# A change to a kernel

A Trainium2 kernel in Tile for eight cores. Each change is traced through the code before it is run; then its result is given, and at the end why.

## The inputs

From the reference program:

~~~python
kernel_name = 'mk_adj_preln_d2_adj_512_aa432c'
def setup_float32(seed: int = 0):
    np.random.seed(seed)
    _w = jnp.asarray
    def _rec_inputs():
        import jax
        import jax.numpy as jnp
        _gk = jax.random.key(0)
        x = -0.0003929 + 0.9999 * jax.random.normal(jax.random.fold_in(_gk, 1), (32, 512, 512), jnp.float32)
        _w = (1.0 + jnp.arange(512, dtype=jnp.float32)) ** -0.5
        _w = _w / _w.mean()
        _pij = jnp.clip(0.03125 * _w[:, None] * _w[None, :], 0.0, 1.0)
        _a = jax.random.uniform(jax.random.fold_in(_gk, 2), (32, 512, 512)) < _pij
        _a = jnp.logical_or(_a, jnp.eye(512, dtype=bool))
        _af = _a.astype(jnp.float32)
        _af = _af * jax.random.uniform(jax.random.fold_in(_gk, 3), (32, 512, 512), jnp.float32, 0.05, 1)
        adj = _af
        _nm = jnp.ones((32, 512), dtype=bool)
        nodemask = jnp.where(_nm, 1.0, 0.0).astype(jnp.float32)
        return x, adj, nodemask
    x, adj, nodemask = _rec_inputs()
    def _L0_gnn_setup():
        import jax, jax.numpy as jnp
        import numpy as np
        EPS = 1e-06
        key = jax.random.key(0)
        k1, k2, k3 = jax.random.split(key, 3)
        B, N, F, O = (8, 4096, 512, 512)
        x = jax.random.normal(k1, (B, N, F), dtype=jnp.float32)
        adj = jax.random.uniform(k2, (B, N, N), dtype=jnp.float32)
        W = jax.random.normal(k3, (O, 2 * F), dtype=jnp.float32) * (1.0 / np.sqrt(2 * F))
        return {'x': x, 'adj': adj, 'W': W}
    _L0_gnn_all = _L0_gnn_setup()
    _L0_gnn_in = {k: v for k, v in _L0_gnn_all.items() if k in ('W', )}
    del _L0_gnn_all
    def _L1_gnn_setup():
        import jax, jax.numpy as jnp
        import numpy as np
        B, N, IN_DIM, ATT_DIM = (2, 8192, 512, 512)
        key = jax.random.key(0)
        k1, k2, k3, k4 = jax.random.split(key, 4)
        X = jax.random.normal(k1, (B, N, IN_DIM), dtype=jnp.float32)
        adj = jax.random.uniform(k2, (B, N, N), dtype=jnp.float32)
        mask = jnp.ones((B, N), dtype=jnp.float32)
        Wqk = jax.random.normal(k3, (IN_DIM, 2 * ATT_DIM), dtype=jnp.float32) / np.sqrt(IN_DIM)
        Wv = jax.random.normal(k4, (IN_DIM, IN_DIM), dtype=jnp.float32) / np.sqrt(IN_DIM)
        return {'X': X, 'adj': adj, 'mask': mask, 'Wqk': Wqk, 'Wv': Wv}
    _L1_gnn_all = _L1_gnn_setup()
    _L1_gnn_in = {k: v for k, v in _L1_gnn_all.items() if k in ('Wqk', 'Wv', )}
    del _L1_gnn_all
    return {
        "x": x,
        "adj": adj,
        "nodemask": nodemask,
        "L0_gnn_W": _L0_gnn_in["W"],
        "L1_gnn_Wqk": _L1_gnn_in["Wqk"],
        "L1_gnn_Wv": _L1_gnn_in["Wv"],
    }
def setup_inputs():
    return {k: jnp.asarray(v).astype(jnp.bfloat16) for k, v in setup_float32(0).items()}
~~~

## The kernel

This version passes the check below.

~~~python
from concourse import bass, mybir
from concourse.masks import make_identity
from concourse.libnrt import PhysicalAddress, get_dma_mask_from_physical
from concourse.replica_groups import logical_to_physical_core_id
BF = mybir.dt.bfloat16
F32 = mybir.dt.float32
ACTF = mybir.ActivationFunctionType
ALU = mybir.AluOpType
NB = 4
C = 4
P = 128
N = 512
KB = 1024
ALL = ("core_a", "core_b", "hbm")
def input_shard_spec():
    return {
        "x": (ALL, None, None),
        "adj": (ALL, None, None),
        "nodemask": (ALL, None),
    }
def _sender_masks(arm):
    base = arm.logical - arm.logical % 8
    root = logical_to_physical_core_id(base)
    masks = [get_dma_mask_from_physical(logical_to_physical_core_id(base + r), root) for r in range(8)]
    return PhysicalAddress.from_phys(root), masks
def kernel(tc, ins, outs):
    from contextlib import ExitStack
    with ExitStack() as ctx:
        _kernel(ctx, tc, ins, outs[0])
def _kernel(ctx, tc, ins, out):
    nc = tc.nc
    x, adj, nodemask = ins["x"], ins["adj"], ins["nodemask"]
    w0, wqk, wv = ins["L0_gnn_W"], ins["L1_gnn_Wqk"], ins["L1_gnn_Wv"]
    inv_scale = float(N) ** -0.5
    const = ctx.enter_context(tc.sbuf_pool(name="const", bufs=1))
    keep = ctx.enter_context(tc.sbuf_pool(name="keep", bufs=1))
    big = ctx.enter_context(tc.sbuf_pool(name="big", bufs=1))
    sm = ctx.enter_context(tc.sbuf_pool(name="sm", bufs=2))
    psum = ctx.enter_context(tc.psum_pool(name="ps", bufs=7))
    psmall = ctx.enter_context(tc.psum_pool(name="pss", bufs=1))
    pid = nc.sync.partition_id()
    is0 = pid == 0
    is0a = nc.scalar.partition_id() == 0
    Z = 56 * KB
    def early(shape, name, kb):
        return big.tile(shape, BF, name=name, offset=Z + kb * KB)
    w0t = early([P, 2 * C, N], "w0t", 0)
    wqkt = early([P, 2 * C, N], "wqkt", 8)
    xs = [early([P, C, N], f"x{b}", 16 + 4 * b) for b in range(NB)]
    ats = [keep.tile([P, C, N], BF, name=f"at{b}") for b in range(NB)]
    x1s = [keep.tile([P, C, N], BF, name=f"x1_{b}") for b in range(NB)]
    h1s = [keep.tile([P, C, N], BF, name=f"h1_{b}") for b in range(NB)]
    h1ts = [keep.tile([P, C * C, P], BF, name=f"h1t{b}") for b in range(NB)]
    wvs = const.tile([P, C, N], BF, name="wvs")
    m = const.tile([P, C, N], BF, name="m")
    maskr = const.tile([NB * C, P], BF, name="maskr")
    maskc = const.tile([P, NB * C], F32, name="maskc")
    nmask = const.tile([P, NB * C], F32, name="nmask")
    epsc = const.tile([P, 1], F32, name="epsc")
    nc.vector.memset(epsc[:], 1e-5)
    def dma_t(out_ap, in_ap):
        nc.sync.dma_start_transpose(out=out_ap, in_=in_ap)
    def rows_of(t, b):
        return t[b].rearrange("(c p) f -> p c f", p=P)
    def load_x(b):
        nc.sync.dma_start(out=xs[b][:], in_=rows_of(x, b))
    def load_adj(b):
        nc.sync.dma_start(out=h1s[b][:], in_=rows_of(adj, b))
    for c in (0, 2):
        nc.scalar.dma_start(out=xs[0][:, c : c + 2, :], in_=rows_of(x, 0)[:, c : c + 2, :])
    nc.scalar.preload_act_table_set("natural_log_exp_and_others")
    for d in (0, 2):
        for k in (0, C):
            dma_t(wqkt[:, k + d : k + d + 2, :], wqk[:, (k + d) * P : (k + d + 2) * P])
    dma_t(w0t[:, C:, :], w0[:, N:])
    load_x(1)
    load_adj(1)
    dma_t(w0t[:, :C, :], w0[:, :N])
    dma_t(ats[0][:], adj[0])
    load_x(2)
    identb = const.tile([P, P], BF, name="identb")
    make_identity(nc, identb[:])
    identf = const.tile([P, P], F32, name="identf")
    make_identity(nc, identf[:])
    ones = const.tile([P, 1], BF, name="ones")
    nc.vector.memset(ones[:], 1.0)
    warm = const.tile([P, N], BF, name="warm")
    nc.vector.memset(warm[:], 0.0)
    pw = psum.tile([P, N], F32, name="pw", tag="mm")
    for _ in range(10):
        nc.tensor.matmul(pw[:], warm[:, :P], warm[:], start=True, stop=True)
    def row_stats(src, mv, chunks):
        for c in chunks:
            st = sm.tile([P, 6], F32, name="st", bufs=4)
            nc.vector.bn_stats(out=st[:], in_=src[:, c, :])
            nc.vector.bn_aggr(out=mv[:, c, :], in_=st[:])
    def center_relu(src, mv, dst, c):
        nc.vector.tensor_scalar(
            out=dst[:, c, :], in0=src[:, c, :], scalar1=mv[:, c, 0:1], scalar2=0.0, op0=ALU.subtract, op1=ALU.max
        )
    def inv_std(mv, rs):
        nc.scalar.activation(rs[:], mv[:, :, 1], ACTF.Ln, bias=epsc[:])
        nc.scalar.activation(rs[:], rs[:], ACTF.Exp, scale=-0.5)
    hts, rdegs, rs0s, rs1s = {}, {}, {}, {}
    def inv_deg(b, deg):
        rdeg = rdegs[b] = sm.tile([P, C], F32, name="rdeg")
        nc.vector.tensor_scalar(out=deg[:], in0=deg[:], scalar1=1e-6, scalar2=None, op0=ALU.max)
        nc.vector.reciprocal(rdeg[:], deg[:])
    def prep0_first(m_tail):
        h = early([P, C, N], "h0", 32)
        ht = hts[0] = early([P, C * C, P], "ht0", 40)
        mv = sm.tile([P, C, 2], F32, name="mv")
        rs = rs0s[0] = sm.tile([P, C], F32, name="rs")
        for i in range(0, C, 2):
            pt = psum.tile([P, 2 * N], BF, name="pt0", tag="mm")
            for k in (i, i + 1):
                row_stats(xs[0], mv, [k])
                center_relu(xs[0], mv, h, k)
                half = pt[:, (k - i) * N : (k - i + 1) * N]
                for f in range(C):
                    nc.tensor.transpose(half[:, f * P : (f + 1) * P], h[:, k, f * P : (f + 1) * P], identb[:])
                nc.scalar.copy(ht[:, k * C : (k + 1) * C, :], half.rearrange("p (a b) -> p a b", a=C))
        inv_std(mv, rs)
        m_tail()
    def prep0(b):
        h = early([P, C, N], f"h{b}", 32 + 4 * (b % 2))
        ht = hts[b] = early([P, C * C, P], f"ht{b}", 40 + 4 * (b % 2))
        mv = sm.tile([P, C, 2], F32, name="mv")
        rs = sm.tile([P, C], F32, name="rs")
        deg = sm.tile([P, C], F32, name="deg")
        row_stats(xs[b], mv, range(C))
        inv_std(mv, rs)
        for c in range(C):
            a = h1s[b][:, c, :]
            if b == 1:
                nc.vector.reduce_sum(out=deg[:, c : c + 1], in_=a, axis=mybir.AxisListType.X)
            else:
                nc.scalar.activation(a, a, ACTF.Copy, accum_out=deg[:, c : c + 1])
        inv_deg(b, deg)
        nc.vector.tensor_mul(rs[:], rs[:], deg[:])
        if b == 1:
            for c in range(C):
                center_relu(xs[b], mv, h, c)
                nc.vector.tensor_scalar_mul(h[:, c, :], h[:, c, :], rs[:, c : c + 1])
        else:
            nb = sm.tile([P, C], F32, name="nb")
            nc.vector.scalar_tensor_tensor(
                out=nb[:], in0=mv[:, :, 0], scalar=-1.0, in1=rs[:], op0=ALU.mult, op1=ALU.mult
            )
            for c in range(C):
                nc.scalar.activation(
                    h[:, c, :], xs[b][:, c, :], ACTF.Relu, bias=nb[:, c : c + 1], scale=rs[:, c : c + 1]
                )
        dma_t(ht[:], h[:].rearrange("p c f -> p (c f)"))
    gs = {}
    def layer0_g(b):
        ht = hts[b]
        g = gs[b] = early([P, C, N], f"g{b}", 48 + 4 * (b % 2))
        scale = rdegs[b] if b else rs0s[b]
        for i in range(C):
            pg = psum.tile([P, N], F32, name="pg", tag="mm")
            for f in range(C):
                nc.tensor.matmul(pg[:], ht[:, i * C + f, :], w0t[:, C + f, :], start=f == 0, stop=f == C - 1)
            nc.scalar.activation(g[:, i, :], pg[:], ACTF.Copy, scale=scale[:, i : i + 1])
    def layer0_first():
        at, ht, g = ats[0], hts[0], gs[0]
        x1 = x1s[0]
        for i in range(C):
            po = psum.tile([P, N], F32, name="po", tag="mm")
            for f in range(C):
                nc.tensor.matmul(po[:], ht[:, i * C + f, :], w0t[:, f, :], start=f == 0, stop=f == C - 1)
            nc.scalar.activation(x1[:, i, :], po[:], ACTF.Copy, scale=rs0s[0][:, i : i + 1])
        pd = psmall.tile([P, C], F32, name="pd", tag="small")
        for i in range(C):
            for j in range(C):
                nc.tensor.matmul(
                    pd[:, i : i + 1], at[:, j, i * P : (i + 1) * P], ones[:], start=j == 0, stop=j == C - 1
                )
        deg = sm.tile([P, C], F32, name="deg")
        nc.vector.tensor_copy(deg[:], pd[:])
        inv_deg(0, deg)
        for i in range(C):
            pa = psum.tile([P, N], F32, name="pa", tag="mm")
            for j in range(C):
                nc.tensor.matmul(
                    pa[:], at[:, j, i * P : (i + 1) * P], g[:, j, :], start=j == 0, stop=j == C - 1
                )
            y = sm.tile([P, N], F32, name="y0")
            nc.vector.scalar_tensor_tensor(
                out=y[:], in0=pa[:], scalar=rdegs[0][:, i : i + 1], in1=x1[:, i, :], op0=ALU.mult, op1=ALU.add
            )
            nc.scalar.activation(x1[:, i, :], y[:], ACTF.Relu)
            nc.gpsimd.tensor_add(x1[:, i, :], x1[:, i, :], xs[0][:, i, :])
    def layer0(b):
        at, ht, g = ats[b], hts[b], gs[b]
        for i in range(C):
            po = psum.tile([P, N], F32, name="po", tag="mm")
            for f in range(C):
                nc.tensor.matmul(po[:], ht[:, i * C + f, :], w0t[:, f, :], start=f == 0, stop=False)
            for j in range(C):
                nc.tensor.matmul(po[:], at[:, j, i * P : (i + 1) * P], g[:, j, :], start=False, stop=j == C - 1)
            y = sm.tile([P, N], BF, name="y")
            nc.scalar.activation(y[:], po[:], ACTF.Relu, scale=rdegs[b][:, i : i + 1])
            nc.vector.tensor_add(x1s[b][:, i, :], y[:], xs[b][:, i, :])
    def prep1(b):
        h1 = h1s[b]
        mv = sm.tile([P, C, 2], F32, name="mv")
        rs = rs1s[b] = const.tile([P, C], F32, name=f"rs1_{b}")
        mr = sm.tile([P, C], F32, name="mr")
        row_stats(x1s[b], mv, range(C))
        for c in range(C):
            center_relu(x1s[b], mv, h1, c)
        inv_std(mv, rs)
        nc.vector.tensor_mul(mr[:], maskc[:, b * C : (b + 1) * C], rs[:])
        dma_t(h1ts[b][:], h1[:].rearrange("p c f -> p (c f)"))
        for c in range(C):
            nc.gpsimd.tensor_scalar_mul(h1[:, c, :], h1[:, c, :], mr[:, c : c + 1])
    pqs = [psum.tile([P, N], F32, name="pq", tag="mm") for f in range(C)]
    def m_part(ds):
        for d in ds:
            for f in range(C):
                nc.tensor.matmul(
                    pqs[f][:], wqkt[:, d, f * P : (f + 1) * P], wqkt[:, C + d, :], start=d == 0, stop=d == C - 1
                )
    def m_tail():
        m_part([C - 1])
        for f in range(C):
            if f % 2:
                nc.scalar.copy(m[:, f, :], pqs[f][:])
            else:
                nc.vector.tensor_copy(m[:, f, :], pqs[f][:])
    def setup_mask():
        pm = psmall.tile([P, NB * C], BF, name="pm", tag="small")
        nc.tensor.transpose(pm[:], maskr[:], identb[0 : NB * C, 0 : NB * C])
        nc.vector.tensor_copy(maskc[:], pm[:])
        nc.vector.tensor_scalar_mul(nmask[:], maskc[:], -inv_scale)
    def send(cc, b, i, sems):
        o = os[b]
        n = len(sems)
        groups = [(1, 8)] if n == 1 else [(1, 4), (4, 8)]
        for arm in tc.SwitchCoreId([mybir.EngineType.Pool], n=128):
            root, masks = _sender_masks(arm)
            r = arm.logical % 8
            if r:
                sem = next(s for s, (lo, hi) in zip(sems, groups) if lo <= r < hi)
                cc.remote_dma(
                    recv[b][:, r - 1, i, :], o[:, i, :], remote_sem=sem, pid=root.pnc, routing_id=root.rid,
                    dma_engine_mask=masks[r],
                )
            else:
                if b + i == 0:
                    cc.wait_entry_barrier(synchronizes=[])
                for sem, (lo, hi) in zip(sems, groups):
                    cc.wait_inc(
                        sem, sum(k.bit_count() for k in masks[lo:hi]), acquire=[recv[b][:, lo - 1 : hi - 1, i, :]]
                    )
        rows = slice(i * P, (i + 1) * P)
        nc.scalar.dma_start(out=out[b, rows, :], in_=o[:, i, :], cond=is0a)
        for lo, hi in groups:
            nc.sync.dma_start(
                out=out[NB * lo + b : NB * hi : NB, rows, :].rearrange("r p f -> p r f"),
                in_=recv[b][:, lo - 1 : hi - 1, i, :],
                cond=is0,
            )
    os = {}
    def layer1(b, cc, held):
        x1, at, h1, h1t = x1s[b], ats[b], h1s[b], h1ts[b]
        nm = sm.tile([P, C], F32, name="nm")
        nc.vector.tensor_mul(nm[:], nmask[:, b * C : (b + 1) * C], rs1s[b][:])
        w = sm.tile([P, C], F32, name="w")
        pr = psmall.tile([1, N], F32, name="pr", tag="small")
        mn = sm.tile([1, 2], F32, name="mn")
        def to_row(i):
            nc.tensor.transpose(pr[:, i * P : (i + 1) * P], w[:, i : i + 1], identf[:])
        for i in range(C):
            rows = slice(i * P, (i + 1) * P)
            pt = psum.tile([P, N], F32, name="pt1", tag="mm")
            for f in range(C):
                nc.tensor.matmul(pt[:], h1t[:, i * C + f, :], m[:, f, :], start=f == 0, stop=f == C - 1)
            ts = sm.tile([P, N], F32, name="ts", tag="y0")
            nc.scalar.copy(ts[:], pt[:])
            if i:
                to_row(i - 1)
            pa = psum.tile([P, N], F32, name="pa1", tag="mm")
            for j in range(C):
                nc.tensor.matmul(pa[:], at[:, j, rows], h1[:, j, :], start=j == 0, stop=j == C - 1)
            junk = sm.tile([P, N], BF, name="junk", bufs=1)
            nc.vector.scalar_tensor_tensor(
                out=junk[:], in0=ts[:], scalar=nm[:, i : i + 1], in1=pa[:], op0=ALU.mult, op1=ALU.mult,
                accum_out=w[:, i : i + 1],
            )
        nc.vector.tensor_reduce(out=mn[:, 0:1], in_=pr[:, : (C - 1) * P], axis=mybir.AxisListType.X, op=ALU.min)
        p = sm.tile([P, C], F32, name="p")
        o = os[b] = keep.tile([P, C, N], BF, name="o", bufs=2)
        def v_part(i):
            pv = psum.tile([P, N], F32, name="pv", tag="mm")
            for f in range(C):
                nc.tensor.matmul(pv[:], h1t[:, i * C + f, :], wvs[:, f, :], start=f == 0, stop=f == C - 1)
                yield
            def finish():
                nc.vector.scalar_tensor_tensor(
                    out=o[:, i, :], in0=pv[:], scalar=p[:, i : i + 1], in1=x1[:, i, :], op0=ALU.mult, op1=ALU.add
                )
                send(cc, b, i, cc.sems[b * C + i : b * C + i + 1] if b < NB - 1 else cc.sems[b * C + 2 * i :][:2])
            finishes.append(finish)
        finishes = []
        parts = [held] if held else []
        parts += [v_part(i) for i in range(C - 1)]
        steps = (None for part in parts for _ in part)
        def run(n):
            for _ in range(n):
                next(steps)
        run(C - 1)
        to_row(C - 1)
        nc.vector.tensor_reduce(out=mn[:, 1:2], in_=pr[:, (C - 1) * P :], axis=mybir.AxisListType.X, op=ALU.min)
        mx = sm.tile([1, 1], F32, name="mx")
        nc.vector.tensor_reduce(out=mx[:], in_=mn[:], axis=mybir.AxisListType.X, op=ALU.min)
        e = sm.tile([1, N], BF, name="e", bufs=1)
        z = sm.tile([1, 1], F32, name="z")
        nc.scalar.activation(e[:], pr[:], ACTF.Exp, bias=mx[:], scale=-1.0, accum_out=z[:])
        zr = sm.tile([1, 1], BF, name="zr")
        with nc.allow_low_precision("a factor of bf16 results"):
            nc.vector.reciprocal(zr[:], z[:])
        run(6)
        pp = psmall.tile([P, C], F32, name="pp", tag="small")
        for i in range(C):
            nc.tensor.matmul(pp[:, i : i + 1], e[:, i * P : (i + 1) * P], zr[:], start=True, stop=True)
        nc.vector.tensor_mul(p[:], pp[:], rs1s[b][:])
        for _ in steps:
            pass
        for finish in finishes:
            finish()
        def last():
            yield from v_part(C - 1)
            finishes[-1]()
        return last()
    m_part(range(C - 1))
    prep0_first(m_tail)
    layer0_g(0)
    prep0(1)
    after_prep1 = tc.cur_priority
    load_adj(2)
    dma_t(ats[1][:], adj[1])
    load_x(3)
    layer0_first()
    after_first = tc.cur_priority
    load_adj(3)
    dma_t(ats[2][:], adj[2])
    nc.sync.dma_start(out=maskr[:], in_=nodemask[:, :].rearrange("b (c p) -> (b c) p", p=P))
    nc.sync.dma_start(out=wvs[:], in_=wv[:, :].rearrange("(c p) d -> p c d", p=P))
    layer0_g(1)
    with tc.high_priority(offset=tc.cur_priority - after_prep1):
        prep0(2)
    setup_mask()
    layer0(1)
    dma_t(ats[3][:], adj[3])
    layer0_g(2)
    prep1(0)
    with tc.high_priority(offset=tc.cur_priority - after_first):
        prep0(3)
    layer0(2)
    layer0_g(3)
    prep1(1)
    prep1(2)
    layer0(3)
    prep1(3)
    fence = const.tile([P, NB], BF, name="fence")
    for b in range(NB):
        nc.gpsimd.tensor_copy(fence[:, b : b + 1], h1ts[b][:, C * C - 1, P - 1 : P])
    recv = [big.tile([P, 7, C, N], BF, name=f"recv{b}", offset=28 * KB * b) for b in range(NB)]
    with tc.collective(
        replica_groups=[list(range(8))], shared_outs=[t[:] for t in recv], sems=(NB + 1) * C
    ) as cc:
        held = None
        for b in range(NB):
            held = layer1(b, cc, held)
        for _ in held:
            pass
~~~

## The check

Each version is built for the chip and then run in the instruction-level simulator with its race detector on. The run must end, and the outputs must be finite and agree with the reference within bounds. A version can fail by a data race, a semaphore race, a deadlock, NaN or inf, wrong values, a read of memory that it has not written, or a refusal by the build. The simulator fills memory that was never written with NaN and refuses most reads of bytes that still belong to an earlier tile. Tile gives a tile its slot at its first write; tiles of one tag take their slots in the order in which the code first writes them, while other ready work may be reordered; a deadlock over slots is found when the kernel is built.

## Change 1, to the kernel above

~~~diff
--- before.py
+++ after.py
@@ -11,6 +11,7 @@
 P = 128
 N = 512
 KB = 1024
+HELD = 256
 ALL = ("core_a", "core_b", "hbm")
 def input_shard_spec():
     return {
@@ -234,32 +235,35 @@
         nc.tensor.transpose(pm[:], maskr[:], identb[0 : NB * C, 0 : NB * C])
         nc.vector.tensor_copy(maskc[:], pm[:])
         nc.vector.tensor_scalar_mul(nmask[:], maskc[:], -inv_scale)
-    def send(cc, b, i, sems):
+    sems_used = [0]
+    def send(cc, b, i, cols):
         o = os[b]
-        n = len(sems)
-        groups = [(1, 8)] if n == 1 else [(1, 4), (4, 8)]
+        groups = [(1, 8)] if b < NB - 2 else [(1, 4), (4, 8)]
+        sems = cc.sems[sems_used[0] : sems_used[0] + len(groups)]
+        sem_first = sems_used[0] == 0
+        sems_used[0] += len(groups)
         for arm in tc.SwitchCoreId([mybir.EngineType.Pool], n=128):
             root, masks = _sender_masks(arm)
             r = arm.logical % 8
             if r:
                 sem = next(s for s, (lo, hi) in zip(sems, groups) if lo <= r < hi)
                 cc.remote_dma(
-                    recv[b][:, r - 1, i, :], o[:, i, :], remote_sem=sem, pid=root.pnc, routing_id=root.rid,
+                    recv[b][:, r - 1, i, cols], o[:, i, cols], remote_sem=sem, pid=root.pnc, routing_id=root.rid,
                     dma_engine_mask=masks[r],
                 )
             else:
-                if b + i == 0:
+                if sem_first:
                     cc.wait_entry_barrier(synchronizes=[])
                 for sem, (lo, hi) in zip(sems, groups):
                     cc.wait_inc(
-                        sem, sum(k.bit_count() for k in masks[lo:hi]), acquire=[recv[b][:, lo - 1 : hi - 1, i, :]]
+                        sem, sum(k.bit_count() for k in masks[lo:hi]), acquire=[recv[b][:, lo - 1 : hi - 1, i, cols]]
                     )
         rows = slice(i * P, (i + 1) * P)
-        nc.scalar.dma_start(out=out[b, rows, :], in_=o[:, i, :], cond=is0a)
+        nc.scalar.dma_start(out=out[b, rows, cols], in_=o[:, i, cols], cond=is0a)
         for lo, hi in groups:
             nc.sync.dma_start(
-                out=out[NB * lo + b : NB * hi : NB, rows, :].rearrange("r p f -> p r f"),
-                in_=recv[b][:, lo - 1 : hi - 1, i, :],
+                out=out[NB * lo + b : NB * hi : NB, rows, cols].rearrange("r p f -> p r f"),
+                in_=recv[b][:, lo - 1 : hi - 1, i, cols],
                 cond=is0,
             )
     os = {}
@@ -292,20 +296,21 @@
         nc.vector.tensor_reduce(out=mn[:, 0:1], in_=pr[:, : (C - 1) * P], axis=mybir.AxisListType.X, op=ALU.min)
         p = sm.tile([P, C], F32, name="p")
         o = os[b] = keep.tile([P, C, N], BF, name="o", bufs=2)
-        def v_part(i):
+        def v_part(i, cols=slice(0, N)):
             pv = psum.tile([P, N], F32, name="pv", tag="mm")
-            for f in range(C):
-                nc.tensor.matmul(pv[:], h1t[:, i * C + f, :], wvs[:, f, :], start=f == 0, stop=f == C - 1)
-                yield
+            pv = pv[:, : cols.stop - cols.start]
             def finish():
                 nc.vector.scalar_tensor_tensor(
-                    out=o[:, i, :], in0=pv[:], scalar=p[:, i : i + 1], in1=x1[:, i, :], op0=ALU.mult, op1=ALU.add
-                )
-                send(cc, b, i, cc.sems[b * C + i : b * C + i + 1] if b < NB - 1 else cc.sems[b * C + 2 * i :][:2])
+                    out=o[:, i, cols], in0=pv, scalar=p[:, i : i + 1], in1=x1[:, i, cols], op0=ALU.mult, op1=ALU.add
+                )
+                send(cc, b, i, cols)
             finishes.append(finish)
+            for f in range(C):
+                nc.tensor.matmul(pv, h1t[:, i * C + f, :], wvs[:, f, cols], start=f == 0, stop=f == C - 1)
+                yield
         finishes = []
-        parts = [held] if held else []
-        parts += [v_part(i) for i in range(C - 1)]
+        parts = [held[0]] if held else []
+        parts += [v_part(i) for i in range(C - 1)] + [v_part(C - 1, slice(0, HELD))]
         steps = (None for part in parts for _ in part)
         def run(n):
             for _ in range(n):
@@ -321,6 +326,9 @@
         zr = sm.tile([1, 1], BF, name="zr")
         with nc.allow_low_precision("a factor of bf16 results"):
             nc.vector.reciprocal(zr[:], z[:])
+        run(1)
+        if held:
+            held[1]()
         run(6)
         pp = psmall.tile([P, C], F32, name="pp", tag="small")
         for i in range(C):
@@ -330,10 +338,8 @@
             pass
         for finish in finishes:
             finish()
-        def last():
-            yield from v_part(C - 1)
-            finishes[-1]()
-        return last()
+        rest = v_part(C - 1, slice(HELD, N))
+        return rest, lambda: finishes[-1]()
     m_part(range(C - 1))
     prep0_first(m_tail)
     layer0_g(0)
@@ -369,10 +375,11 @@
         nc.gpsimd.tensor_copy(fence[:, b : b + 1], h1ts[b][:, C * C - 1, P - 1 : P])
     recv = [big.tile([P, 7, C, N], BF, name=f"recv{b}", offset=28 * KB * b) for b in range(NB)]
     with tc.collective(
-        replica_groups=[list(range(8))], shared_outs=[t[:] for t in recv], sems=(NB + 1) * C
+        replica_groups=[list(range(8))], shared_outs=[t[:] for t in recv], sems=6 * (C + 1)
     ) as cc:
         held = None
         for b in range(NB):
             held = layer1(b, cc, held)
-        for _ in held:
+        for _ in held[0]:
             pass
+        held[1]()
~~~

### Trace

1. The diff, hunk by hunk.
- `HELD = 256` is a new constant.
- `send(cc, b, i, cols)` now takes its semaphores from a running counter `sems_used`, splits into two groups for b = 2 and 3, and narrows `o`, `recv` and `out` to `cols`.
- `v_part(i, cols)` uses a slice of a `pv` tile (tag "mm") and appends `finish` before its matmuls. `parts` gains the first half of chunk 3.
- `run(1)` and `held[1]()` are inserted after the reciprocal.
- `last()` is replaced by a pair of a generator and a lambda.
- `sems` becomes `6 * (C + 1)`, and the tail drains `held[0]` and calls `held[1]()`.

2. Is the semaphore count right? Sends per image are chunks 0, 1, 2, the left half of 3 and the right half of 3, so five. For b = 0 and 1, `groups` has one entry: 5 + 5 = 10. For b = 2 and 3 it has two: 10 + 10 = 20. The total is 30, and `6 * (C + 1)` is 30. The first send takes `sems[0:1]`; image 0's right half, sent from layer 1, takes `[4:5]`; image 1 takes 5 to 9; image 2 starts at 10; the last send takes `[28:30]`. No slice is short and none overlaps. The Trainium skill's overview gives 256 hardware semaphores per NeuronCore, of which some are reserved; ten more are small.

3. Can different arms see different semaphores? `sems`, `sem_first` and the counter step are computed before `for arm in tc.SwitchCoreId(...)`, so all arms of one send share them. With one group, r = 1..7 all satisfy `1 <= r < 8`, and the root waits for `masks[1:8]`. With two, r = 1..3 increment the first and 4..7 the second, waited with `masks[1:4]` and `masks[4:8]`. Each semaphore has one wait and is used by one send only, so no foreign increment can satisfy a wait.

4. Does the entry barrier still come once and first? `sem_first` is true only when the counter is 0, which is the call b = 0, i = 0 from layer 0's `for finish in finishes`. The held half of image 0 is traced in layer 1, with the counter at 4. The old test `b + i == 0` selected the same single send.

5. Do the acquired bytes match those written? A sender writes `recv[b][:, r - 1, i, cols]`; the root acquires `lo - 1 : hi - 1` at the same i and cols, and the sync DMA reads that same region. For b = 2 the output rows are `6:16:4`, three rows against slots 0..2, and `18:32:4`, four rows against slots 3..6. Shapes agree. Across the sends of one image the columns 0:512 for i = 0..2, then 0:256 and 256:512 for i = 3, cover `recv[b]` exactly once, and `out` likewise. A half row is 512 bytes per partition.

6. When is the right half's `finish` registered? `rest = v_part(C - 1, slice(HELD, N))` runs none of its body. Layer b's `finishes` therefore holds four entries, for chunks 0, 1, 2 and the left half, when `for finish in finishes` runs. In layer b + 1 the first `next` allocates `pv`, appends the fifth entry to the old layer's list, and issues matmul f = 0. The lambda reads `finishes[-1]` only when called, so it gets that fifth entry. A call before the first `next` would repeat the left half; that needs the step count checked.

7. Counting steps. In layer 1, `run(C - 1)` takes three: held f = 0, 1, 2. `run(1)` takes held f = 3, which has `stop=True`, and pauses at the yield after it. `held[1]()` then reads a complete accumulation. `run(6)` takes four of chunk 0 and two of chunk 1. The remaining ten are drained after the pp matmuls. In layer 0 there is no held part: 3 + 1 + 6 = 10 of 16, so `next` never exhausts. After layer 3, `for _ in held[0]` issues all four and `held[1]()` finishes image 3.

8. Are the names in the late `finish` those of the old image? `p`, `x1`, `o`, `b`, `cols` and `pv` are closures of the earlier `layer1` call and its `v_part` call. `send` takes `o = os[b]` with the old b, which later layers do not overwrite.

9. Slots of `p` and `o`. `p` has two buffers: image b's is last read by `held[1]()` in layer b + 1, and the tile that reuses it is written in layer b + 2. `o` has `bufs=2`: `o_b` receives its right half in layer b + 1 and is sent there; `o_{b+2}` is first written by layer b + 2's finishes. In layer 2, `held[1]()` for image 1 is traced before the finishes of image 2. Reuse waits for the sends, which do not wait on the later image's compute.

10. Could the PSUM ring of seven lock? Number one layer's "mm" tiles: pt and pa pairs 0..7, held 8, v0..v3 9..12. At the pp matmuls the unfinished parts are v0 and v1; afterwards v2 and the left half join them. v3 needs the slot of tile 5, pa2, whose reader was traced earlier. Next layer's pt0 needs tile 6; pt1 (15) needs the held tile, whose finish was traced earlier; pa1 (16) needs v0, freed by its finish. `p` depends on pp, which sits in the separate small bank and only waits for `pr`'s readers. Even if five parts are pending at once they fit in seven. No cycle forms.

11. Are the half-width operands legal? The matmul writes `pv[:, :256]`, 1 KiB of one 2 KiB bank; `wvs[:, f, cols]` is also 256 wide. `start` clears the bank's bits, but no other group shares that bank, and the to_row transposes go to `pr`. The finishing Vector instruction has one PSUM tensor, `pv`, with `x1` and `p` in SBUF; the PSUM page allows one PSUM tensor input. It reads only the 256 columns written.

12. Neighbours of the inserted work. On VectorE the held finish follows the reciprocal and waits on TensorE's held f = 3, which was traced before it and needs nothing from this layer's `p`. On Pool the root's held `wait_inc` waits for senders whose matching send precedes their own later work. Non-roots wait on the root only for entry. Layer 1 issues no Pool arithmetic that could be trapped behind the root's wait. The sync DMAs keep the same order as those waits.

13. Are early `recv` arrivals over old tiles any looser? The fence copies and the barrier are untouched, and no send precedes the first one. This closes as far as the printed lines go.

14. Weighing. No fault was found. The riskiest new access is the delayed read of `pv` by `finishes[-1]()`, closed by `run(C - 1)` plus `run(1)` and by `finishes.append(finish)` ahead of the loop. Residual doubt rests on the builder's treatment of thirty collective semaphores and column-sliced remote writes, which the printed lines do not show. The forecast is a pass.

Verdict before the run: it passes the check (chance of passing: 87 in 100).

### Result

The version passed the check.

## Why change 1 passed

A near version failed with a data race:

~~~text
concourse.bass_interp.WorkerRaceCondition: Worker process crashed during simulation: 1 (exit code 1)
Worker 1 raised bass_rust.RaceCondition: Multi-core race on recv0_806: prior op issued by core 4, current op issued by core 4 (detected on core 0)
WRITE(recv0_806) without proper synchronization with prior op WRITE(recv0_806) that updates collective_3_88 to 8, but this WRITE only waited on collective_3_88 >= 0.
[cut]
~~~

From that version to this one:

~~~diff
--- before.py
+++ after.py
@@ -300,7 +300,4 @@
             pv = psum.tile([P, N], F32, name="pv", tag="mm")
             pv = pv[:, : cols.stop - cols.start]
-            for f in range(C):
-                nc.tensor.matmul(pv, h1t[:, i * C + f, :], wvs[:, f, cols], start=f == 0, stop=f == C - 1)
-                yield
             def finish():
                 nc.vector.scalar_tensor_tensor(
@@ -309,4 +306,7 @@
                 send(cc, b, i, cols)
             finishes.append(finish)
+            for f in range(C):
+                nc.tensor.matmul(pv, h1t[:, i * C + f, :], wvs[:, f, cols], start=f == 0, stop=f == C - 1)
+                yield
         finishes = []
         parts = [held[0]] if held else []
@@ -327,7 +327,8 @@
         with nc.allow_low_precision("a factor of bf16 results"):
             nc.vector.reciprocal(zr[:], z[:])
+        run(1)
         if held:
             held[1]()
-        run(7)
+        run(6)
         pp = psmall.tile([P, C], F32, name="pp", tag="small")
         for i in range(C):
~~~

The easiest place to break was `return rest, lambda: finishes[-1]()`: the lambda picks whichever entry is last when called. Here `finishes.append(finish)` stands ahead of the matmul loop, so the right half's first step registers it. `run(C - 1)` and `run(1)` then issue all four of its matmuls before `held[1]()`, so that finish reads a complete sum.

In the near version the append followed the loop and `held[1]()` came after only three steps. The right half was not registered, so `finishes[-1]` was still the left half of chunk 3. The lambda sent that half again, under a fresh semaphore, to the same bytes `recv[b][:, r - 1, 3, 0:256]`. The message shows core 4 writing `recv0_806` twice with the second write waiting only for `collective_3_88 >= 0`. The slice is not named, but in the printed code the left half of chunk 3 is the only part of image 0 that one core sends twice to the same bytes, and its first send, the fourth of all, takes `cc.sems[3]`, which fits `collective_3_88`.

Adding `run(1)` alone would not have helped: the generator would pause at its fourth yield, still before the append. Moving the append alone would leave the finish ahead of the fourth matmul (neither was run). That these two remote writes to the same bytes need an order comes from the message; which finish is called comes from the code.

On a chip. No chip run of this version is shown, and a pass in the simulator leaves that open.

The trace in hindsight. The forecast was right. Steps 6 and 7 decided it: step 6 even names the failure, a call that "would repeat the left half", and step 7's counts (3 + 1 held steps, then six, ten left of 20) recompute correctly.

Step 12 is false in "the root's held `wait_inc` waits for senders": by default it executes nothing and holds no engine; the root's later accesses to the acquired bytes, here the sync DMAs, wait. Step 10's "the unfinished parts are v0 and v1" fails for layer 0, where ten steps also start v2, making three; seven slots still suffice.

Step 13 closed its question only as far as the printed lines go. The run settles the doubt over thirty semaphores and column-sliced writes for the build and simulator only.

To carry over. When a change defers a callback that picks the last entry of a list filled by a generator, count the `next` calls made before it runs, and check that they reach both the append and the last matmul of the group.
